# A change to a kernel

A Trainium2 kernel in Tile for eight cores. Each change is traced through the code before it is run; then its result is given, and at the end why.

## The inputs

From the reference program:

~~~python
kernel_name = 'mk_flamingo_gated_d1_seqx_r4_2591c2'
~~~

The reference program's inputs, by name, type and shape, before any split over the cores:

~~~text
x: bfloat16 [16, 256, 256]
ctx_1024: bfloat16 [16, 256, 256]
g_xattn: bfloat16 [1]
g_ffn: bfloat16 [1]
L0_xattn_Wq: bfloat16 [256, 256]
L0_xattn_bq: bfloat16 [256]
L0_xattn_Wk: bfloat16 [256, 256]
L0_xattn_bk: bfloat16 [256]
L0_xattn_Wv: bfloat16 [256, 256]
L0_xattn_bv: bfloat16 [256]
L0_xattn_Wo: bfloat16 [256, 256]
L0_xattn_bo: bfloat16 [256]
L0_ffn_Wr: bfloat16 [256, 8]
L0_ffn_br: bfloat16 [8]
L0_ffn_W1: bfloat16 [8, 256, 1024]
L0_ffn_b1: bfloat16 [8, 1024]
L0_ffn_W2: bfloat16 [8, 1024, 256]
L0_ffn_b2: bfloat16 [8, 256]
~~~

## The kernel

This version passes the check below.

~~~python
from concourse import mybir, bass
from concourse.masks import make_identity
from concourse.libnrt import PhysicalAddress, logical_to_physical_core_id
from concourse.kernels.custom_comms.operand import get_peer_info
BF = mybir.dt.bfloat16
F32 = mybir.dt.float32
I32 = mybir.dt.int32
U32 = mybir.dt.uint32
ACT = mybir.ActivationFunctionType
OP = mybir.AluOpType
AX = mybir.AxisListType
NU = 6
NT = 12
NCH = 4
def input_shard_spec():
    s = (("core_a", "core_b", "hbm"), None, None)
    return {"x": s, "ctx_1024": s}
def peer(arm, r):
    l = arm.logical - arm.logical % 8 + r
    return PhysicalAddress.from_phys(logical_to_physical_core_id(l, arm.pa.node_id), arm.pa.node_id)
def kernel(tc, ins, outs):
    nc = tc.nc
    V, S, G, T = nc.vector, nc.scalar, nc.gpsimd, nc.tensor
    with (
        tc.sbuf_pool(name="cst", bufs=1) as cp,
        tc.sbuf_pool(name="E", bufs=1) as ep,
        tc.sbuf_pool(name="wrk", bufs=2) as wp,
        tc.sbuf_pool(name="hbuf", bufs=3) as hp,
        tc.psum_pool(name="pH", bufs=2) as pH,
        tc.psum_pool(name="pM", bufs=2) as pM,
    ):
        pools = {}
        pS_cm = tc.psum_pool(name="pS", bufs=2)
        pools["S"] = pS_cm.__enter__()
        def big(name):
            return pools["S"].tile([128, 2, 512], F32, name=name, tag="S")
        def pg(name):
            return pools["G"].tile([128, 512], F32, name=name, tag="G")
        def ph(name, dt=F32):
            return pH.tile([128, 512 if dt == F32 else 1024], dt, name=name, tag="H")
        def pm(name, dt=F32):
            return pM.tile([128, 512 if dt == F32 else 1024], dt, name=name, tag="M")
        def ct(shape, dt, name):
            return cp.tile(shape, dt, name=name)
        ENG = mybir.EngineType
        sched = tc.manual_schedule(engines={ENG.PE, ENG.Activation, ENG.DVE, ENG.Pool, ENG.SP})
        sched.__enter__()
        warm = ct([128, 1], F32, "warm")
        V.memset(warm[:], 0.0)
        S.activation(warm[:], warm[:], ACT.Sqrt)
        zer = ct([128, 512], BF, "zer")
        V.memset(zer[:], 0.0)
        eps = ct([128, 1], F32, "eps")
        nh = ct([128, 2, 1], F32, "nh")
        V.memset(nh[:], -0.5)
        V.memset(eps[:], 1e-5)
        xin, cin = ins["x"], ins["ctx_1024"]
        x_sb = [ct([128, 2, 256], BF, "x_sb%d" % b) for b in range(2)]
        c_sb = [ct([128, 2, 256], BF, "c_sb%d" % b) for b in range(2)]
        W = {n: ct([128, 2, 256], BF, n) for n in ("Wq", "Wk", "Wv", "Wo")}
        def ldw(eng, n):
            eng.dma_start(out=W[n][:], in_=ins["L0_xattn_" + n][:, :].rearrange("(c p) n -> p c n", p=128))
        def ldx(eng, t, src, b):
            eng.dma_start(out=t[b][:], in_=src[b].rearrange("(h p) d -> p h d", p=128))
        brow = ct([4, 128], BF, "brow")
        gg = ct([128, 2], BF, "gg")
        bo = ct([1, 256], BF, "bo")
        Wr = ct([128, 2, 8], BF, "Wr")
        br = ct([128, 8], BF, "br")
        b1n = ct([8, 1024], BF, "b1n")
        b2n = ct([128, 256], BF, "b2n")
        G.memset(b2n[:], 0.0)
        ldx(nc.sync, x_sb, xin, 0)
        ldx(nc.scalar, c_sb, cin, 0)
        ldw(nc.scalar, "Wk")
        ldw(nc.sync, "Wq")
        ldw(nc.sync, "Wv")
        ldx(nc.sync, c_sb, cin, 1)
        ldx(nc.sync, x_sb, xin, 1)
        ldw(nc.sync, "Wo")
        W1 = ct([128, 8, 2, 1024], BF, "W1")
        W2 = ct([128, 8, 8, 256], BF, "W2")
        for e in range(8):
            nc.sync.dma_start(out=W1[:, e], in_=ins["L0_ffn_W1"][e].rearrange("(c p) h -> p c h", p=128))
            nc.sync.dma_start(out=W2[:, e], in_=ins["L0_ffn_W2"][e].rearrange("(c p) d -> p c d", p=128))
        ident = ct([128, 128], BF, "ident")
        ut = ct([128, 128], BF, "ut")
        pidx = ct([128, 1], I32, "pidx")
        io128i = ct([128, 128], I32, "io128i")
        G.memset(ident[:], 0.0)
        G.affine_select(out=ident[:], in_=ident[:], compare_op=OP.not_equal, fill=1.0, base=0, pattern=[[-1, 128]], channel_multiplier=1)
        G.iota(pidx[:], pattern=[[0, 1]], base=0, channel_multiplier=1)
        G.iota(io128i[:], pattern=[[1, 128]], base=0, channel_multiplier=0)
        G.memset(ut[:], 0.0)
        G.affine_select(out=ut[:], in_=ut[:], compare_op=OP.is_ge, fill=1.0, base=0, pattern=[[-1, 128]], channel_multiplier=1)
        nc.gpsimd.dma_start(out=brow[0:2, :], in_=ins["L0_xattn_bq"][:].rearrange("(a b) -> a b", a=2))
        nc.gpsimd.dma_start(out=brow[2:4, :], in_=ins["L0_xattn_bv"][:].rearrange("(a b) -> a b", a=2))
        nc.gpsimd.dma_start(out=gg[:, 0:1], in_=ins["g_xattn"][:].unsqueeze(0).broadcast_to([128, 1]))
        nc.gpsimd.dma_start(out=gg[:, 1:2], in_=ins["g_ffn"][:].unsqueeze(0).broadcast_to([128, 1]))
        nc.gpsimd.dma_start(out=bo[:], in_=ins["L0_xattn_bo"][:].unsqueeze(0))
        nc.gpsimd.dma_start(out=Wr[:], in_=ins["L0_ffn_Wr"][:, :].rearrange("(c p) n -> p c n", p=128))
        nc.gpsimd.dma_start(out=br[:], in_=ins["L0_ffn_br"][:].unsqueeze(0).broadcast_to([128, 8]))
        nc.gpsimd.dma_start(out=b1n[:], in_=ins["L0_ffn_b1"][:, :])
        nc.gpsimd.dma_start(out=b2n[0:8, :], in_=ins["L0_ffn_b2"][:, :])
        iom = ct([128, 128, 8], BF, "iom")
        io64 = ct([128, 64, NU], BF, "io64")
        G.tensor_scalar(iom[:], io128i[:].unsqueeze(2).broadcast_to([128, 128, 8]), -256.0, None, OP.add)
        G.tensor_copy(io64[:], io128i[:, 0:64].unsqueeze(2).broadcast_to([128, 64, NU]))
        pm16 = ct([128, 2], F32, "pm16")
        half = ct([128, 1], I32, "half")
        bqk = ct([128, 2], F32, "bqk")
        bvT = ct([128, 2], BF, "bvT")
        tbo = ct([128, 2, 256], BF, "tbo")
        row0 = ct([128, 128], BF, "row0")
        tboT = ct([128, 2], F32, "tboT")
        csn = ct([128, 8], F32, "csn")
        def consts1():
            V.tensor_single_scalar(half[:], pidx[:], 16, op=OP.bitwise_and)
            V.tensor_scalar(pm16[:, 1:2], half[:], 1.0 / 16, None, OP.mult)
            V.tensor_scalar(pm16[:, 0:1], pm16[:, 1:2], -1.0, 1.0, OP.mult, OP.add)
        def biases1():
            tpb = ph("tpb", BF)
            T.transpose(tpb[:, 0:4], brow[:], ident[0:4, 0:4])
            V.tensor_copy(bqk[:], tpb[:, 0:2])
            V.tensor_copy(bvT[:], tpb[:, 2:4])
        def biases2():
            p = ph("tbop")
            for k in range(2):
                T.matmul(p[0:1, 0:256], bvT[:, k:k + 1], W["Wo"][:, k], start=k == 0, stop=False)
            T.matmul(p[0:1, 0:256], ones[0:1, 0:1], bo[:], start=False, stop=True)
            for k in range(2):
                T.matmul(p[:, 256:264], ones[:], Wr[:, k], start=k == 0, stop=k == 1)
            for dk in range(2):
                ds_ = slice(dk * 128, dk * 128 + 128)
                for k in range(2):
                    T.matmul(p[:, 272 + dk:273 + dk], W["Wo"][:, k, ds_], bvT[:, k:k + 1], start=k == 0, stop=False)
                T.matmul(p[:, 272 + dk:273 + dk], bo[0:1, ds_], ones[0:1, 0:1], start=False, stop=True)
            V.tensor_scalar(tbo[0:1], p[0:1, 0:256].unsqueeze(1).broadcast_to([1, 2, 256]), tg[0:1, 0:1], None, OP.mult)
            V.tensor_scalar(csn[:], p[:, 256:264], -1.0, None, OP.mult)
            V.tensor_scalar(tboT[:], p[:, 272:274], tg[:, 0:1], None, OP.mult)
        def ln_stats(src, name):
            st = wp.tile([128, 2, 6], F32, name=name + "st", tag="st")
            mv = wp.tile([128, 2, 2], F32, name=name + "mv", tag="mv")
            for i in range(2):
                V.bn_stats(st[:, i], src(i))
            for i in range(2):
                V.bn_aggr(mv[:, i], st[:, i])
            return mv
        def ln_rstd(mv, name):
            t = wp.tile([128, 2, 1], F32, name=name + "t", tag="nt")
            z = wp.tile([128, 2, 1], F32, name=name + "z", tag="nz")
            a = wp.tile([128, 2, 1], F32, name=name + "a", tag="na")
            y = wp.tile([128, 2, 1], F32, name=name + "y", tag="ny")
            V.tensor_scalar(t[:], mv[:, :, 1:2], 1e-5, None, OP.add)
            if name == "l2":
                G.tensor_tensor(y[:], t[:], nh[:], OP.pow)
                yield y
                return
            V.tensor_scalar(y[:].bitcast(I32), t[:].bitcast(I32), -0.5, 1597463007.0, OP.mult, OP.add)
            V.tensor_scalar(z[:], t[:], -0.5, None, OP.mult)
            yield y
            for _ in range(2):
                V.tensor_tensor(a[:], y[:], y[:], OP.mult)
                yield y
                V.tensor_tensor(a[:], a[:], z[:], OP.mult)
                yield y
                V.scalar_tensor_tensor(y[:], a[:], 1.5, y[:], OP.add, OP.mult)
                yield y
        cT = [ct([128, 2, 256], BF, "cT%d" % b) for b in range(2)]
        xnb = ct([128, 2, 256], BF, "xnb")
        xnT = [ct([128, 2, 256], BF, "xnT%d" % b) for b in range(2)]
        qT = [ct([128, 2, 256], BF, "qT%d" % b) for b in range(2)]
        kT = [ct([128, 2, 2, 256], BF, "kT%d" % b) for b in range(2)]
        vp = [ct([128, 2, 16, 17], BF, "vp%d" % b) for b in range(2)]
        def tr_in(src):
            tp = ph("tp", BF)
            for k in range(2):
                for i in range(2):
                    T.transpose(tp[:, k * 256 + i * 128:k * 256 + i * 128 + 128], src[:, i, k * 128:k * 128 + 128], ident[:])
            return tp
        def evac(eng, dst, src):
            if eng is S:
                S.copy(dst, src)
            else:
                eng.tensor_copy(dst, src)
        def mmk(b, w, src, p):
            for m in range(2):
                for k in range(2):
                    T.matmul(p[m], W[w][:, k, m * 128:m * 128 + 128], src[b][:, k], start=k == 0, stop=k == 1)
        def evk(b, m, p, act):
            for par in range(2):
                if act:
                    S.activation(kT[b][:, par, m], p[m], ACT.Copy, scale=pm16[:, par:par + 1])
                else:
                    V.tensor_scalar(kT[b][:, par, m], p[m], pm16[:, par:par + 1], None, OP.mult)
        def evk2(b, pt, act):
            for par in range(2):
                o = kT[b][:, par].rearrange("p m t -> p (m t)")
                if act:
                    S.activation(o, pt, ACT.Copy, scale=pm16[:, par:par + 1])
                else:
                    V.tensor_scalar(o, pt, pm16[:, par:par + 1], None, OP.mult)
        def evq(b, m, p):
            V.tensor_scalar(qT[b][:, m], p[m], bqk[:, m:m + 1], None, OP.add)
        def mmv(b):
            p = ph("vps")
            for i in range(2):
                for k in range(2):
                    T.matmul(p[:, i * 256:i * 256 + 256], cT[b][:, k, i * 128:i * 128 + 128], W["Wv"][:, k], start=k == 0, stop=k == 1)
            return p
        def evv(b, p):
            V.tensor_scalar(vp[b][:, :, :, 0:16], p[:].rearrange("p (i h d) -> p i h d", i=2, d=16), tg[:, 0:1], None, OP.mult)
        def xnorm(b, mv1, rs1):
            xn = xnb
            for i in range(2):
                V.tensor_scalar(xn[:, i], x_sb[b][:, i], mv1[:, i, 0:1], rs1[:, i], OP.subtract, OP.mult)
            return xn
        E = [ep.tile([128, 2, 16, 256], BF, name="E%d" % b, tag="E%d" % b) for b in range(2)]
        spare = []
        def dm(n=2):
            for _ in range(n):
                T.matmul(spare[-1], zer[:, 0:128], zer[:, 0:240], start=True, stop=True)
        def score_tile(b, g, kc, nd=2):
            m, rp = g // 2, g % 2
            sp = big("sp")
            if nd < 0:
                for i in range(-nd):
                    T.matmul(sp[:, i], zer[:, 0:128], zer[:], start=True, stop=True)
            else:
                dm(nd)
            for par in range(2):
                for j in range(2):
                    r = 32 * (2 * rp + j)
                    T.matmul(sp[:, j, par * 256:par * 256 + 256], kT[b][r:r + 32, par, m, kc * 128:kc * 128 + 128],
                             qT[b][r:r + 32, m, :], start=True, stop=True, tile_position=(r, 0))
            S.activation(E[b][:, kc, g * 4:g * 4 + 4, :].rearrange("p h q -> p (h q)"),
                         sp[:].rearrange("p a b -> p (a b)"), ACT.Exp, scale=0.25)
        def av(b, o3, h, hd):
            for kc in range(2):
                T.matmul(o3[h][:, hd], E[b][:, kc, hd, h * 128:h * 128 + 128], vp[b][:, kc, hd], start=kc == 0, stop=kc == 1)
        def av_tile():
            t = pm("avp")
            spare.append(t[:, 272:512])
            return t[:, 0:272].rearrange("p (h d) -> p h d", d=17)
        tg = ct([128, 2], F32, "tg")
        x2 = [ct([128, 2, 256], F32, "x2%d" % b) for b in range(2)]
        mine = [ct([128, 256], BF, "mine%d" % c) for c in range(4)]
        x2Tb = ct([128, 2, 256], F32, "x2Tb")
        rdall = ct([128, 64], F32, "rdall")
        flag = ct([1, 1], I32, "flag")
        fs = ct([1, 16], F32, "fs")
        fr = ct([1, 8, 16], F32, "fr")
        def attn_tail(b, o3, d, pt):
            aos = []
            tp = pt("aot", BF)
            xp = ph("x2p")
            T.matmul(xp[:], row0[:], tbo[:].rearrange("p a d -> p (a d)"), start=True, stop=False)
            T.matmul(xp[:], ident[:], x_sb[b][:].rearrange("p h d -> p (h d)"), start=False, stop=False)
            aT = wp.tile([128, 2, 2, 128], BF, name="aT", tag="aT")
            rd = rdall[:, 32 * b:32 * b + 32].rearrange("p (h n o) -> p h n o", h=2, o=1)
            for h in range(2):
                V.reciprocal(rd[:, h], o3[h][:, :, 16:17])
            for h in range(2):
                ao = wp.tile([128, 16, 16], BF, name="ao", tag="ao")
                V.tensor_tensor(ao[:], o3[h][:, :, 0:16], rd[:, h].broadcast_to([128, 16, 16]), OP.mult)
                aos.append(ao[:].rearrange("p h d -> p (h d)"))
            yield 1
            for h in range(2):
                for k in range(2):
                    T.transpose(tp[:, k * 256 + h * 128:k * 256 + h * 128 + 128], aos[h][:, k * 128:k * 128 + 128], ident[:])
            V.tensor_copy(aT[:].rearrange("p k h t -> p (k h t)"), tp[:, 0:512])
            yield 1
            def wo():
                for h in range(2):
                    for k in range(2):
                        T.matmul(xp[:, h * 256:h * 256 + 256], aT[:, k, h], W["Wo"][:, k], start=False, stop=h + k == 2)
            if b == 1:
                wo()
                xts = [pt("x2Tp")[:, 0:256], ph("x2Tq")[:, 0:256]]
            else:
                xt = pt("x2Tp")
                xts = [xt[:, 0:256], xt[:, 256:512]]
            for dk in range(2):
                o = xts[dk]
                ds_ = slice(dk * 128, dk * 128 + 128)
                for k in range(2):
                    T.matmul(o, W["Wo"][:, k, ds_], aT[:, k].rearrange("p h t -> p (h t)"), start=k == 0, stop=False)
                for h in range(2):
                    T.matmul(o[:, h * 128:h * 128 + 128], x_sb[b][:, h, ds_], ident[:], start=False, stop=h == 1)
            st = wp.tile([128, 2, 6], F32, name="l2st", tag="st")
            mv = wp.tile([128, 2, 2], F32, name="l2mv", tag="mv")
            x2T = x2Tb
            if b == 0:
                xs = x2Tb[:].rearrange("p k t -> p (k t)").bitcast(BF).rearrange("p (s k t) -> p s k t", s=2, k=2)
                for dk in range(2):
                    V.tensor_scalar(xs[:, 0, dk], xts[dk], tboT[:, dk:dk + 1], None, OP.add)
                for dk in range(2):
                    V.scalar_tensor_tensor(xs[:, 1, dk], xts[dk], tboT[:, dk:dk + 1], xs[:, 0, dk], OP.add, OP.subtract)
                x2T = xs
            else:
                for i in range(2):
                    V.bn_stats(st[:, i], xp[:, i * 256:i * 256 + 256])
                for dk in range(2):
                    S.activation(x2T[:, dk], xts[dk], ACT.Identity, bias=tboT[:, dk:dk + 1])
                S.copy(x2[b][:].rearrange("p h d -> p (h d)"), xp[:])
            yield 1
            if b == 0:
                wo()
                for i in range(2):
                    V.bn_stats(st[:, i], xp[:, i * 256:i * 256 + 256])
                S.copy(x2[b][:].rearrange("p h d -> p (h d)"), xp[:])
            for i in range(2):
                V.bn_aggr(mv[:, i], st[:, i])
            yield 1
            for rs in ln_rstd(mv, "l2"):
                pass
            d["mv"], d["x2T"], d["rs"] = mv, x2T, rs
            yield 1
        UO = ct([128, 512], BF, "UO")
        ones = ct([128, 128], BF, "ones")
        U8 = ct([8, 3, 8], BF, "U8")
        io8 = ct([128, 8], U32, "io8")
        iof = ct([8, NT], F32, "iof")
        thr = ct([8, NU], F32, "thr")
        cB = ct([8, NT], F32, "cB")
        ecol = ct([8, 1], BF, "ecol")
        nbm = ct([128, 8, 8], F32, "nbm")
        def consts3():
            V.scalar_tensor_tensor(UO[:, 0:128], ident[:], -512.0, ut[:], OP.mult, OP.add)
            V.tensor_copy(io8[:], io128i[:, 0:8])
        def consts4():
            tp = ph("b1tp", BF)
            for c in range(8):
                T.transpose(tp[:, c * 8:c * 8 + 8], b1n[:, c * 128:c * 128 + 128], ident[0:8, 0:8])
            S.copy(nbm[:].rearrange("p c e -> p (c e)"), tp[:, 0:64])
        def consts5():
            G.tensor_copy(U8[:, 0], ut[0:8, 0:8])
            G.tensor_tensor(U8[:, 1], ut[0:8, 0:8], ident[0:8, 0:8], OP.add)
            G.tensor_scalar(U8[:, 2], ut[0:8, 0:8], 64.0, None, OP.mult)
            G.tensor_copy(iof[:], io128i[0:8, 0:NT])
            G.tensor_scalar(thr[:], iof[:, 0:NU], 64.0, 128.0, OP.mult, OP.add)
            G.tensor_scalar(cB[:], iof[:], -64.0, 640.0, OP.mult, OP.add)
            G.tensor_copy(ecol[:], pidx[0:8, :])
        Wrf = ct([128, 2, 8], F32, "Wrf")
        G.tensor_copy(Wrf[:], Wr[:])
        xh = [ct([128, 256], BF, "xh%d" % c) for c in range(4)]
        M = ct([128, 4, 2, 8], BF, "M")
        mx = ct([128, 4, 8], F32, "mx")
        P = [ct([128, 128, 8], BF, "P%d" % c) for c in range(4)]
        PU = ct([128, 4, 64, NU], BF, "PU")
        gt = [ct([128, 2, 8], BF, "gt%d" % b) for b in range(2)]
        gT = ct([128, 512], BF, "gT")
        G.memset(gT[:], 0.0)
        oh = ct([8, NT], BF, "oh")
        ui = ct([1, NT], I32, "ui")
        nbu = ct([128, 8, NT], F32, "nbu")
        wu = ct([128, 4, NT], BF, "wu")
        gu = ct([128, 4, NT], BF, "gu")
        xgq = [[ct([128, 512], BF, "xg%d%d" % (q, k)) for k in range(2)] for q in range(2)]
        xgu = [ct([128, 384], BF, "xgu%d" % k) for k in range(2)]
        GT = [ct([128, 8, 128], BF, "GT%d" % c) for c in range(4)]
        GU = [ct([128, 512], BF, "GU%d" % j) for j in range(3)]
        y = [ct([128, 256], BF, "y%d" % i) for i in range(11)]
        rkb = ct([8, 512], BF, "rkb")
        wmb = [ct([128, 2, 8], BF, "wm%d" % b) for b in range(2)]
        nub = ct([8, 1], BF, "nub")
        def logits(b, d):
            c0 = 2 * b
            mv, x2T, rs = d["mv"], d["x2T"], d["rs"]
            L = wp.tile([128, 2, 8], F32, name="L", tag="L")
            ix = wp.tile([128, 2, 8], U32, name="ix", tag="ix")
            lg = ph("lg")
            for h in range(2):
                if b == 0:
                    for i in range(4):
                        T.matmul(lg[:, h * 8:h * 8 + 8], x2T[:, i // 2, i % 2, h * 128:h * 128 + 128], Wr[:, i % 2], start=i == 0, stop=i == 3)
                else:
                    for k in range(2):
                        T.matmul(lg[:, h * 8:h * 8 + 8], x2T[:, k, h * 128:h * 128 + 128], Wrf[:, k], start=k == 0, stop=k == 1)
            yield 1
            for h in range(2):
                V.scalar_tensor_tensor(L[:, h], csn[:], mv[:, h, 0:1], lg[:, h * 8:h * 8 + 8], OP.mult, OP.add)
            for h in range(2):
                V.scalar_tensor_tensor(L[:, h], L[:, h], rs[:, h], br[:], OP.mult, OP.add)
            for h in range(2):
                V.max(mx[:, c0 + h], L[:, h])
            for h in range(2):
                V.max_index(ix[:, h], mx[:, c0 + h], L[:, h])
            V.tensor_tensor(M[:, c0:c0 + 2], io8[:].unsqueeze(1).unsqueeze(1).broadcast_to([128, 2, 2, 8]),
                            ix[:, :, 0:2].unsqueeze(3).broadcast_to([128, 2, 2, 8]), OP.is_equal)
            nmr = wp.tile([128, 2, 1], F32, name="nmr", tag="nmr")
            V.scalar_tensor_tensor(nmr[:], mv[:, :, 0:1], -1.0, rs[:], OP.mult, OP.mult)
            for h in range(2):
                if b == 1:
                    S.activation(xh[c0 + h][:], x2[b][:, h], ACT.Identity, scale=rs[:, h], bias=nmr[:, h])
                else:
                    G.tensor_scalar(xh[c0 + h][:], x2[b][:, h], mv[:, h, 0:1], rs[:, h], OP.subtract, OP.mult)
            yield 1
        def ranks(b):
            c0 = 2 * b
            wmt = ph("wmt")
            for h in range(2):
                o = wmt[:, h * 8:h * 8 + 8]
                for k in range(2):
                    T.matmul(o, UO[:, 0:128], M[:, c0 + h, k], start=k == 0, stop=c0 + h == 0 and k == 1)
                for c in range(c0 + h):
                    for k in range(2):
                        T.matmul(o, ones[:], M[:, c, k], start=False, stop=c == c0 + h - 1 and k == 1)
            yield 1
            wm = wmb[b]
            V.tensor_scalar(wm[:], wmt[:, 0:16].rearrange("p (h e) -> p h e", h=2), 256.0, None, OP.add)
            yield 1
            for q in range(2):
                es = slice(4 * q, 4 * q + 4)
                for h in range(2):
                    V.tensor_tensor(P[c0 + h][:, :, es], iom[:, :, es], wm[:, h, es].unsqueeze(1).broadcast_to([128, 128, 4]), OP.is_equal)
                    yield 1
        def gather_mm(gps, cs, qs=(0, 1), ks=(0, 1)):
            for q in qs:
                for k in ks:
                    for c in cs:
                        T.matmul(gps[q][k][:], xh[c][:, k * 128:k * 128 + 128], P[c][:, :, 4 * q:4 * q + 4].rearrange("p s e -> p e s"),
                                 start=c == 0, stop=c == 3)
        def gather_ev(gps, q):
            V.tensor_copy(xgq[q][0][:], gps[q][0][:])
            S.copy(xgq[q][1][:], gps[q][1][:])
        def tables():
            st = ph("stp")
            for c in range(4):
                for k in range(2):
                    T.matmul(st[0:8, 8:9], M[:, c, k], ones[:, 0:1], start=c + k == 0, stop=c + k == 4)
            yield 1
            cm = wp.tile([8, NU], F32, name="cm", tag="cm")
            V.tensor_scalar(cm[:], thr[:], st[0:8, 8:9], None, OP.is_lt)
            yield 1
            nu = wp.tile([8, 1], F32, name="nu", tag="nu")
            V.tensor_reduce(nu[:], cm[:], AX.X, OP.add)
            yield 1
            V.tensor_copy(nub[:], nu[:])
            yield 1
            for v in range(3):
                T.matmul(st[0:8, v:v + 1], U8[:, v], nub[:], start=True, stop=True)
            yield 1
            se = wp.tile([8, 3], F32, name="se", tag="se")
            V.tensor_copy(se[:], st[0:8, 0:3])
            lt = wp.tile([8, NT], F32, name="lt", tag="lt")
            V.tensor_scalar(lt[:], iof[:], se[:, 1:2], None, OP.is_lt)
            V.scalar_tensor_tensor(oh[:], iof[:], se[:, 0:1], lt[:], OP.is_ge, OP.mult)
            yield 1
            st2 = ph("stq")
            T.matmul(st2[0:1, 0:NT], ecol[:], oh[:], start=True, stop=True)
            V.tensor_copy(ui[:], st2[0:1, 0:NT])
            yield 1
            rk = ph("rk", BF)
            for c in range(4):
                T.transpose(rk[0:8, c * 128:c * 128 + 128], wmb[c // 2][:, c % 2], ident[:])
            B = wp.tile([8, NT], BF, name="B", tag="B")
            V.scalar_tensor_tensor(B[:], cB[:], se[:, 2:3], oh[:], OP.add, OP.mult)
            V.tensor_copy(rkb[:], rk[0:8, 0:512])
            yield 1
            yield 1
            for c in range(4):
                o = st2[:, 64 + c * NT:64 + (c + 1) * NT]
                T.matmul(o, rkb[:, c * 128:c * 128 + 128], oh[:], start=True, stop=False)
                T.matmul(o, ones[0:8, :], B[:], start=False, stop=True)
            for c in range(8):
                T.matmul(st2[:, 128 + c * NT:128 + c * NT + NT], b1n[:, c * 128:c * 128 + 128], oh[:], start=True, stop=True)
            V.tensor_scalar(wu[:], st2[:, 64:64 + 4 * NT].rearrange("p (h c) -> p h c", h=4), -512.0, None, OP.add)
            V.tensor_copy(nbu[:], st2[:, 128:128 + 8 * NT].rearrange("p (c u) -> p c u", u=NT))
            yield 1
        def fetch(u0, wub):
            for j in range(NU):
                r = nc.sync.value_load(ui[0:1, u0 + j:u0 + j + 1], min_val=0, max_val=7)
                nc.sync.dma_start(out=wub[j][:, 0:2048].rearrange("p (c h) -> p c h", c=2),
                                  in_=ins["L0_ffn_W1"][bass.ds(r, 1)].rearrange("o (c p) h -> p (o c) h", p=128))
                nc.sync.dma_start(out=wub[j][:, 2048:4096].rearrange("p (c d) -> p c d", c=8),
                                  in_=ins["L0_ffn_W2"][bass.ds(r, 1)].rearrange("o (c p) d -> p (o c) d", p=128))
        def unit_gather(u0):
            V.tensor_tensor(PU[:], io64[:].unsqueeze(1).broadcast_to([128, 4, 64, NU]),
                            wu[:, :, u0:u0 + NU].unsqueeze(2).broadcast_to([128, 4, 64, NU]), OP.is_equal)
            yield 1
            yield 1
            for k in range(2):
                gp = pm("gp")
                for c in range(4):
                    T.matmul(gp[:, 0:64 * NU], xh[c][:, k * 128:k * 128 + 128], PU[:, c].rearrange("p s e -> p e s"), start=c == 0, stop=c == 3)
                evac((V, S)[k], xgu[k][:], gp[:, 0:64 * NU])
                yield 1
        def gates(b):
            c0 = 2 * b
            cs = slice(c0, c0 + 2)
            dd = wp.tile([128, 2, 1], F32, name="dd", tag="dd")
            V.tensor_tensor(dd[:], mx[:, cs, 1:2], mx[:, cs, 0:1], OP.subtract)
            ee = wp.tile([128, 2, 1], F32, name="ee", tag="ee")
            S.activation(ee[:], dd[:], ACT.Exp)
            yield 1
            gk = wp.tile([128, 2, 2], F32, name="gk", tag="gk")
            V.tensor_scalar(gk[:, :, 0:1], ee[:], 1.0, None, OP.add)
            V.reciprocal(gk[:, :, 0:1], gk[:, :, 0:1])
            yield 1
            V.tensor_scalar(gk[:, :, 0:1], gk[:, :, 0:1], tg[:, 1:2], None, OP.mult)
            V.tensor_tensor(gk[:, :, 1:2], gk[:, :, 0:1], ee[:], OP.mult)
            yield 1
            gm = wp.tile([128, 2, 2, 8], F32, name="gm", tag="gm")
            V.tensor_tensor(gm[:], M[:, cs], gk[:].unsqueeze(3).broadcast_to([128, 2, 2, 8]), OP.mult)
            V.tensor_tensor(gt[b][:], gm[:, :, 0], gm[:, :, 1], OP.add)
            yield 1
        def pgate(cs):
            for c in cs:
                G.tensor_tensor(P[c][:], P[c][:], gt[c // 2][:, c % 2].unsqueeze(1).broadcast_to([128, 128, 8]), OP.mult)
        def gates2(u0=0):
            tpg = ph("tpg", BF)
            for c in range(4):
                T.transpose(tpg[0:8, c * 128:c * 128 + 128], gt[c // 2][:, c % 2], ident[:])
            S.copy(gT[0:8, :], tpg[0:8, 0:512])
            yield 1
            gp = ph("gup")
            for c in range(4):
                T.matmul(gp[:, c * NT:c * NT + NT], gT[0:8, c * 128:c * 128 + 128], oh[:], start=True, stop=True)
            S.copy(gu[:], gp[:, 0:4 * NT].rearrange("p (h c) -> p h c", h=4))
            pugate(u0)
            yield 1
        def pugate(u0):
            G.tensor_tensor(PU[:], PU[:], gu[:, :, u0:u0 + NU].unsqueeze(2).broadcast_to([128, 4, 64, NU]), OP.mult)
        def trans_main(cs):
            for c in cs:
                tp = ph("gtp", BF)
                for i in range(8):
                    T.transpose(tp[:, i * 128:i * 128 + 128], P[c][:, :, i], ident[:])
                S.copy(GT[c][:].rearrange("p i t -> p (i t)"), tp[:])
                yield 1
        def trans_unit():
            for j in range(NU // 2):
                tp = ph("gtp", BF)
                for c in range(4):
                    o = tp[:, c * 128:c * 128 + 128]
                    T.transpose(o[0:64], PU[:, c, :, 2 * j], ident[:])
                    T.transpose(o[64:128], PU[:, c, :, 2 * j + 1], ident[:], tile_position=(0, 64))
                S.copy(GU[j][:], tp[:, 0:512])
                yield 1
        def relu_bias(eng, dst, src, bias):
            for i, (d, x, bb) in enumerate(zip(dst, src, bias)):
                if eng is S:
                    S.activation(d, x, ACT.Relu, bias=bb)
                else:
                    V.tensor_scalar(d, x, bb, 0.0, OP.add, OP.max)
        def moe_main():
            pend = None
            for e in range(9):
                hs = None
                if e < 8:
                    hs = hp.tile([128, 8, 128], BF, name="hs", tag="hs128")
                    for q in range(2):
                        hps = pg("hps")
                        for i in range(4):
                            for k in range(2):
                                c = 4 * q + i
                                T.matmul(hps[:, i * 128:i * 128 + 128], W1[:, e, k, c * 128:c * 128 + 128],
                                         xgq[e // 4][k][:, e % 4 * 128:e % 4 * 128 + 128], start=k == 0, stop=k == 1)
                        relu_bias((V, S)[q], [hs[:, 4 * q + i] for i in range(4)], [hps[:, i * 128:i * 128 + 128] for i in range(4)],
                                  [nbm[:, 4 * q + i, e:e + 1] for i in range(4)])
                        if q == 0 and pend is not None:
                            yp = pm("yp")
                            for c in range(4):
                                T.matmul(yp[:, 0:256], pend[:, c], W2[:, e - 1, c], start=c == 0, stop=False)
                        yield 1
                if pend is not None:
                    if e == 8:
                        yp = pm("yp")
                    for c in range(4 if e < 8 else 0, 8):
                        T.matmul(yp[:, 0:256], pend[:, c], W2[:, e - 1, c], start=c == 0, stop=c == 7)
                    S.copy(y[e - 1][:], yp[:, 0:256])
                    yield 1
                pend = hs
        def moe_units(u0, wub):
            pend = None
            for j in range(NU // 2 + 1):
                hss = None
                if j < NU // 2:
                    hss = []
                    hst = hp.tile([128, 2, 8, 64], BF, name="hsu", tag="hs128")
                    for t in range(2):
                        u = 2 * j + t
                        hs = hst[:, t]
                        hps = pg("hps")
                        for c in range(8):
                            for k in range(2):
                                T.matmul(hps[:, c * 64:c * 64 + 64], wub[u][:, k * 1024 + c * 128:k * 1024 + c * 128 + 128],
                                         xgu[k][:, u * 64:u * 64 + 64], start=k == 0, stop=k == 1)
                        relu_bias((V, S)[t], [hs[:, c] for c in range(8)], [hps[:, c * 64:c * 64 + 64] for c in range(8)],
                                  [nbu[:, c, u0 + u:u0 + u + 1] for c in range(8)])
                        hss.append(hs)
                        yield 1
                if pend is not None:
                    yp = pm("yp")
                    for c in range(8):
                        for t in range(2):
                            kw = {"tile_position": (0, 64)} if t else {}
                            T.matmul(yp[64 * t:64 * t + 64, 0:256], pend[t][:, c], wub[2 * j - 2 + t][:, 2048 + c * 256:2304 + c * 256],
                                     start=c == 0, stop=c == 7, **kw)
                    S.copy(y[7 + j][:], yp[:, 0:256])
                    yield 1
                pend = hss
        def gtab(i, c):
            return GT[c][:, i] if i < 8 else GU[i - 8][:, c * 128:c * 128 + 128]
        def comb(c):
            op = pg("outp")
            o = op[:, 0:256]
            T.matmul(o, gT[:, c * 128:c * 128 + 128], b2n[:], start=True, stop=False)
            for i in range(11):
                T.matmul(o, gtab(i, c), y[i][:], start=False, stop=i == 10)
            V.tensor_tensor(mine[c][:], o, x2[c // 2][:, c % 2], OP.add)
        def guard():
            t1 = x2Tb[:, 0, 0:64]
            cn = wp.tile([128, 1], F32, name="gcn", tag="gcn")
            cb = wp.tile([128, 1], BF, name="gcb", tag="gcb")
            f1 = wp.tile([1, 1], F32, name="gf1", tag="gf1")
            V.tensor_scalar(t1, rdall[:], 1e-30, None, OP.is_ge)
            yield 1
            V.scalar_tensor_tensor(t1, rdall[:], 1e20, t1, OP.is_le, OP.mult)
            yield 1
            V.tensor_reduce(cn[:], t1, AX.X, OP.add)
            yield 1
            V.tensor_copy(cb[:], cn[:])
            yield 1
            yield 1
            fp = ph("gfp")
            T.matmul(fp[0:1, 0:1], cb[:], ones[:, 0:1], start=True, stop=True)
            T.matmul(fp[0:1, 1:2], nub[:], ones[0:8, 0:1], start=True, stop=True)
            yield 1
            V.tensor_scalar(f1[:], fp[0:1, 0:1], 8191.5, None, OP.is_lt)
            V.scalar_tensor_tensor(fs[:, 0:1], fp[0:1, 1:2], NU + 0.5, f1[:], OP.is_gt, OP.max)
            yield 1
        def exact_attention(b):
            E[b] = ep.tile([128, 2, 16, 256], BF, name="Ex%d" % b, tag="E%d" % b)
            o3 = [av_tile(), av_tile()]
            for g in range(4):
                for i in range(4):
                    hd = 4 * g + i
                    m, r, par = hd // 8, hd % 8 // 2, hd % 2
                    for h in range(2):
                        qp = ph("xs")
                        T.matmul(qp[:, 0:256], qT[b][32 * r:32 * r + 32, m, h * 128:h * 128 + 128], kT[b][32 * r:32 * r + 32, par, m, :],
                                 start=True, stop=True, tile_position=(32 * r, 0))
                        nm = wp.tile([128, 1], F32, name="nm", tag="nm")
                        V.tensor_reduce(nm[:], qp[:, 0:256], AX.X, OP.max)
                        V.tensor_scalar(nm[:], nm[:], -0.25, None, OP.mult)
                        ex = xnb[:, h]
                        S.activation(ex, qp[:, 0:256], ACT.Exp, bias=nm[:], scale=0.25)
                        tp = ph("xt", BF)
                        for kc in range(2):
                            T.transpose(tp[:, kc * 128:kc * 128 + 128], ex[:, kc * 128:kc * 128 + 128], ident[:])
                        V.tensor_copy(E[b][:, :, hd, h * 128:h * 128 + 128], tp[:, 0:256].rearrange("p (k q) -> p k q", k=2))
                AVb(b, o3, g)
            return o3
        def exact_path():
            for b in range(2):
                d = {}
                run(attn_tail(b, exact_attention(b), d, pm))
                run(logits(b, d))
                run(ranks(b))
                run(gates(b))
            gps = [[pg("gps"), pg("gps")], [pg("gps"), pg("gps")]]
            gather_mm(gps, (0, 1, 2, 3))
            gather_ev(gps, 0)
            gather_ev(gps, 1)
            run(tables())
            pgate((0, 1, 2, 3))
            run(moe_main())
            run(trans_main((0, 1, 2, 3)))
            for u0 in (NU, 0):
                wub = units_alloc()
                fetch(u0, wub)
                run(unit_gather(u0))
                run(gates2(u0))
                run(trans_unit())
                run(moe_units(u0, wub))
                if u0:
                    for c in range(4):
                        op = pg("outp")
                        for i in range(8, 11):
                            T.matmul(op[:, 0:256], gtab(i, c), y[i][:], start=i == 8, stop=i == 10)
                        V.tensor_tensor(x2[c // 2][:, c % 2], op[:, 0:256], x2[c // 2][:, c % 2], OP.add)
            for c in range(4):
                comb(c)
        wub2 = ct([128, 2, 4096], BF, "wub2")
        def units_alloc():
            w = []
            for b in range(2):
                t = ep.tile([128, 2, 4096], BF, name="wub%d" % b, tag="E%d" % b)
                w += [t[:, 0], t[:, 1]]
            return w + [wub2[:, 0], wub2[:, 1]]
        def run(g):
            for _ in g:
                pass
        def weave(a, b, na=1, nb=1):
            da = db = False
            while not (da and db):
                for _ in range(na):
                    if not da and next(a, 0) == 0:
                        da = True
                for _ in range(nb):
                    if not db and next(b, 0) == 0:
                        db = True
        def chain(*gs):
            for g in gs:
                for _ in g:
                    yield 1
        wps = pm("warmps")
        def dummy(n, t=wps):
            for _ in range(n):
                T.matmul(t[:, 0:512], zer[:, 0:128], zer[:], start=True, stop=True)
        consts1()
        consts5()
        V.memset(fs[:], 0.0)
        V.memset(ones[:], 1.0)
        for b in range(2):
            V.memset(vp[b][:, :, :, 16:17], 1.0)
        V.memset(UO[:, 128:512], 1.0)
        G.memset(tbo[:], 0.0)
        G.memset(row0[:], 0.0)
        G.memset(row0[0:1, :], 1.0)
        dummy(5)
        mv = ln_stats(lambda i: x_sb[0][:, i], "l1")
        tp = tr_in(c_sb[0])
        S.copy(cT[0][:].rearrange("p k t -> p (k t)"), tp[:, 0:512])
        sd = wp.tile([128, 2, 1], F32, name="sd", tag="sd")
        S.activation(sd[:], mv[:, :, 1:2], ACT.Sqrt, bias=eps[:])
        S.activation(warm[:], warm[:], ACT.Exp)
        rs = wp.tile([128, 2, 1], F32, name="rs0", tag="rs0")
        V.reciprocal(rs[:], sd[:])
        xn = xnorm(0, mv, rs)
        dummy(1)
        kt = big("kp")
        pk = [kt[:, m, 0:256] for m in range(2)]
        mmk(0, "Wk", cT, pk)
        for m in range(2):
            evk(0, m, pk, True)
        dummy(1)
        tp = tr_in(xn)
        V.tensor_copy(xnT[0][:].rearrange("p k t -> p (k t)"), tp[:, 0:512])
        biases1()
        dummy(1)
        qt = big("qp")
        pq = [qt[:, m, 0:256] for m in range(2)]
        mmk(0, "Wq", xnT, pq)
        for m in range(2):
            evq(0, m, pq)
        S.activation(tg[:, 0:1], gg[:, 0:1], ACT.Tanh)
        S.activation(tg[:, 1:2], gg[:, 1:2], ACT.Tanh)
        d0, d1 = {}, {}
        def AVb(b, o3, g):
            for hd in range(4 * g, 4 * g + 4):
                for h in range(2):
                    av(b, o3, h, hd)
        def halves(p):
            return [p[:, 0:256], p[:, 256:512]]
        spare.append(wps[:, 0:240])
        score_tile(0, 0, 0, 2)
        p = mmv(0)
        mv = ln_stats(lambda i: x_sb[1][:, i], "l1")
        evv(0, p)
        score_tile(0, 0, 1, 2)
        tp = tr_in(c_sb[1])
        V.tensor_copy(cT[1][:].rearrange("p k t -> p (k t)"), tp[:, 0:512])
        score_tile(0, 1, 0, 2)
        rg = ln_rstd(mv, "l1")
        for _ in range(3):
            rs = next(rg)
        pk = ph("kp1")
        mmk(1, "Wk", cT, halves(pk))
        evk2(1, pk[:], False)
        score_tile(0, 1, 1, 3)
        for rs in rg:
            pass
        xn = xnorm(1, mv, rs)
        o0 = [av_tile(), av_tile()]
        AVb(0, o0, 0)
        score_tile(0, 2, 0, 3)
        score_tile(0, 2, 1, 3)
        tp = tr_in(xn)
        V.tensor_copy(xnT[1][:].rearrange("p k t -> p (k t)"), tp[:, 0:512])
        AVb(0, o0, 1)
        score_tile(0, 3, 0, 2)
        pq = ph("qp1")
        mmk(1, "Wq", xnT, halves(pq))
        for m in range(2):
            evq(1, m, halves(pq))
        score_tile(0, 3, 1, 3)
        AVb(0, o0, 2)
        p = mmv(1)
        evv(1, p)
        score_tile(1, 0, 0, 4)
        biases2()
        consts3()
        score_tile(1, 0, 1, 3)
        AVb(0, o0, 3)
        t0 = attn_tail(0, o0, d0, ph)
        next(t0)
        score_tile(1, 1, 0, -1)
        o1 = [av_tile(), av_tile()]
        next(t0)
        score_tile(1, 1, 1, 3)
        next(t0)
        score_tile(1, 2, 0, 2)
        AVb(1, o1, 0)
        next(t0)
        score_tile(1, 2, 1, 2)
        next(t0)
        l0 = logits(0, d0)
        next(l0)
        AVb(1, o1, 1)
        score_tile(1, 3, 0, 4)
        next(l0)
        score_tile(1, 3, 1, 6)
        AVb(1, o1, 2)
        r0 = ranks(0)
        consts4()
        dm(1)
        next(r0)
        next(r0)
        next(r0)
        next(r0)
        dm(2)
        AVb(1, o1, 3)
        t1 = attn_tail(1, o1, d1, pm)
        next(t1)
        pS_cm.__exit__(None, None, None)
        pG_cm = tc.psum_pool(name="pG", bufs=4)
        pools["G"] = pG_cm.__enter__()
        gps = [[pg("gps"), pg("gps")], [pg("gps"), pg("gps")]]
        g0 = gates(0)
        next(g0)
        gather_mm(gps, (0, 1), (0,), (0,))
        next(t1)
        next(r0)
        next(r0)
        gather_mm(gps, (0, 1), (0,), (1,))
        next(t1)
        next(t1)
        next(t1)
        l1 = logits(1, d1)
        next(l1)
        gather_mm(gps, (0, 1), (1,))
        run(g0)
        pgate((0, 1))
        next(l1)
        fill = pm("fill")
        dummy(1, fill)
        r1 = ranks(1)
        next(r1)
        dummy(2, fill)
        next(r1)
        next(r1)
        next(r1)
        gather_mm(gps, (2, 3), (0,))
        next(r1)
        next(r1)
        gather_ev(gps, 0)
        tb = tables()
        next(tb)
        gather_mm(gps, (2, 3), (1,))
        next(tb)
        next(tb)
        next(tb)
        next(tb)
        tm = trans_main((0, 1))
        next(tm)
        next(tb)
        gather_ev(gps, 1)
        mm = moe_main()
        next(mm)
        next(tb)
        next(mm)
        wub = units_alloc()
        fetch(0, wub)
        next(tm)
        g1 = gates(1)
        next(g1)
        next(mm)
        next(g1)
        next(mm)
        next(g1)
        next(tb)
        run(g1)
        pgate((2, 3))
        weave(mm, chain(tb, unit_gather(0), gates2(), trans_main((2, 3)), trans_unit(), guard()), 1, 1)
        run(moe_units(0, wub))
        for c in range(4):
            comb(c)
        sched.__exit__(None, None, None)
        O = outs[0][:, :, :].rearrange("(r b) (h p) d -> p r (b h) d", r=8, p=128)
        def gather_out(flags):
            allt_ = ep.tile([128, 4, 8, 256], BF, name="allt", tag="E0")
            allt = [allt_[:, c] for c in range(4)]
            sh = [allt_[:]] + ([fr[:]] if flags else [])
            with tc.collective(replica_groups=[list(range(8))], sems=NCH + flags, shared_outs=sh) as cc:
                if flags:
                    cc.remote_dma_broadcast_einops(fr[:], fs[:], remote_sem=cc.sems[NCH], repeat="R p f -> S p R f")
                for arm in tc.SwitchCoreId([ENG.Pool, ENG.SP, ENG.Activation], n=512):
                    r = arm.logical % 8
                    tgt = peer(arm, 0)
                    if r == 0:
                        cc.wait_entry_barrier(synchronizes=[allt_[:]])
                        tot = sum(bin(get_peer_info(peer(arm, i), tgt).peer_dma_mask).count("1") for i in range(1, 8))
                        for c in range(NCH):
                            nc.gpsimd.dma_start(out=O[:, 0, c], in_=mine[c][:])
                        for c in range(NCH):
                            cc.wait_inc(cc.sems[c], tot, acquire=[allt[c]])
                            (nc.scalar if c % 2 else nc.sync).dma_start(out=O[:, 1:8, c], in_=allt[c][:, 1:8])
                        continue
                    pi = get_peer_info(arm.pa, tgt)
                    for c in range(NCH):
                        cc.remote_dma(allt[c][:, r], mine[c][:], remote_sem=cc.sems[c], pid=pi.peer_pid,
                                      routing_id=pi.peer_routing_id, dma_engine_mask=pi.peer_dma_mask)
                if flags:
                    cc.wait_inc(cc.sems[NCH], 16, acquire=[fr[:]])
        gather_out(1)
        V.tensor_reduce(flag[:], fr[:].rearrange("p r f -> p (r f)"), AX.X, OP.max)
        fv = nc.values_load(flag[0:1, 0:1], min_val=0, max_val=1)
        with tc.If(fv > 0, preferred_fallthrough_block=False):
            exact_path()
            gather_out(0)
        pG_cm.__exit__(None, None, None)
~~~

## The check

Each version is built for the chip and then run in the instruction-level simulator with its race detector on. The run must end, and the outputs must be finite and agree with the reference within bounds. A version can fail by a data race, a semaphore race, a deadlock, NaN or inf, wrong values, a read of memory that it has not written, or a refusal by the build. The simulator fills memory that was never written with NaN and refuses most reads of bytes that still belong to an earlier tile. Tile gives a tile its slot at its first write; tiles of one tag take their slots in the order in which the code first writes them, while other ready work may be reordered; a deadlock over slots is found when the kernel is built.

## Change 1, to the kernel above

~~~diff
--- before.py
+++ after.py
@@ -47,7 +47,7 @@
         sched.__enter__()
         warm = ct([128, 1], F32, "warm")
         V.memset(warm[:], 0.0)
-        S.activation(warm[:], warm[:], ACT.Sqrt)
+        S.activation(warm[:], warm[:], ACT.Exp)
         zer = ct([128, 512], BF, "zer")
         V.memset(zer[:], 0.0)
         eps = ct([128, 1], F32, "eps")
@@ -95,17 +95,8 @@
         G.affine_select(out=ut[:], in_=ut[:], compare_op=OP.is_ge, fill=1.0, base=0, pattern=[[-1, 128]], channel_multiplier=1)
         nc.gpsimd.dma_start(out=brow[0:2, :], in_=ins["L0_xattn_bq"][:].rearrange("(a b) -> a b", a=2))
         nc.gpsimd.dma_start(out=brow[2:4, :], in_=ins["L0_xattn_bv"][:].rearrange("(a b) -> a b", a=2))
-        nc.gpsimd.dma_start(out=gg[:, 0:1], in_=ins["g_xattn"][:].unsqueeze(0).broadcast_to([128, 1]))
-        nc.gpsimd.dma_start(out=gg[:, 1:2], in_=ins["g_ffn"][:].unsqueeze(0).broadcast_to([128, 1]))
-        nc.gpsimd.dma_start(out=bo[:], in_=ins["L0_xattn_bo"][:].unsqueeze(0))
-        nc.gpsimd.dma_start(out=Wr[:], in_=ins["L0_ffn_Wr"][:, :].rearrange("(c p) n -> p c n", p=128))
-        nc.gpsimd.dma_start(out=br[:], in_=ins["L0_ffn_br"][:].unsqueeze(0).broadcast_to([128, 8]))
-        nc.gpsimd.dma_start(out=b1n[:], in_=ins["L0_ffn_b1"][:, :])
-        nc.gpsimd.dma_start(out=b2n[0:8, :], in_=ins["L0_ffn_b2"][:, :])
         iom = ct([128, 128, 8], BF, "iom")
         io64 = ct([128, 64, NU], BF, "io64")
-        G.tensor_scalar(iom[:], io128i[:].unsqueeze(2).broadcast_to([128, 128, 8]), -256.0, None, OP.add)
-        G.tensor_copy(io64[:], io128i[:, 0:64].unsqueeze(2).broadcast_to([128, 64, NU]))
         pm16 = ct([128, 2], F32, "pm16")
         half = ct([128, 1], I32, "half")
         bqk = ct([128, 2], F32, "bqk")
@@ -724,11 +715,19 @@
         mv = ln_stats(lambda i: x_sb[0][:, i], "l1")
         tp = tr_in(c_sb[0])
         S.copy(cT[0][:].rearrange("p k t -> p (k t)"), tp[:, 0:512])
-        sd = wp.tile([128, 2, 1], F32, name="sd", tag="sd")
-        S.activation(sd[:], mv[:, :, 1:2], ACT.Sqrt, bias=eps[:])
-        S.activation(warm[:], warm[:], ACT.Exp)
         rs = wp.tile([128, 2, 1], F32, name="rs0", tag="rs0")
-        V.reciprocal(rs[:], sd[:])
+        te = wp.tile([128, 2, 1], F32, name="te0", tag="te0")
+        V.tensor_scalar(te[:], mv[:, :, 1:2], 1e-5, None, OP.add)
+        G.tensor_tensor(rs[:], te[:], nh[:], OP.pow)
+        nc.gpsimd.dma_start(out=gg[:, 0:1], in_=ins["g_xattn"][:].unsqueeze(0).broadcast_to([128, 1]))
+        nc.gpsimd.dma_start(out=gg[:, 1:2], in_=ins["g_ffn"][:].unsqueeze(0).broadcast_to([128, 1]))
+        nc.gpsimd.dma_start(out=bo[:], in_=ins["L0_xattn_bo"][:].unsqueeze(0))
+        nc.gpsimd.dma_start(out=Wr[:], in_=ins["L0_ffn_Wr"][:, :].rearrange("(c p) n -> p c n", p=128))
+        nc.gpsimd.dma_start(out=br[:], in_=ins["L0_ffn_br"][:].unsqueeze(0).broadcast_to([128, 8]))
+        nc.gpsimd.dma_start(out=b1n[:], in_=ins["L0_ffn_b1"][:, :])
+        nc.gpsimd.dma_start(out=b2n[0:8, :], in_=ins["L0_ffn_b2"][:, :])
+        G.tensor_scalar(iom[:], io128i[:].unsqueeze(2).broadcast_to([128, 128, 8]), -256.0, None, OP.add)
+        G.tensor_copy(io64[:], io128i[:, 0:64].unsqueeze(2).broadcast_to([128, 64, NU]))
         xn = xnorm(0, mv, rs)
         dummy(1)
         kt = big("kp")
@@ -805,23 +804,24 @@
         score_tile(1, 2, 0, 2)
         AVb(1, o1, 0)
         next(t0)
-        score_tile(1, 2, 1, 2)
         next(t0)
         l0 = logits(0, d0)
         next(l0)
+        score_tile(1, 2, 1, 2)
+        next(l0)
         AVb(1, o1, 1)
         score_tile(1, 3, 0, 4)
-        next(l0)
-        score_tile(1, 3, 1, 6)
-        AVb(1, o1, 2)
         r0 = ranks(0)
-        consts4()
-        dm(1)
         next(r0)
         next(r0)
         next(r0)
         next(r0)
-        dm(2)
+        score_tile(1, 3, 1, 6)
+        AVb(1, o1, 2)
+        next(r0)
+        next(r0)
+        consts4()
+        dm(3)
         AVb(1, o1, 3)
         t1 = attn_tail(1, o1, d1, pm)
         next(t1)
@@ -833,23 +833,23 @@
         next(g0)
         gather_mm(gps, (0, 1), (0,), (0,))
         next(t1)
-        next(r0)
-        next(r0)
         gather_mm(gps, (0, 1), (0,), (1,))
+        run(g0)
         next(t1)
         next(t1)
         next(t1)
+        gather_mm(gps, (0, 1), (1,))
         l1 = logits(1, d1)
         next(l1)
-        gather_mm(gps, (0, 1), (1,))
-        run(g0)
         pgate((0, 1))
         next(l1)
+        tm = trans_main((0, 1))
         fill = pm("fill")
         dummy(1, fill)
         r1 = ranks(1)
         next(r1)
-        dummy(2, fill)
+        next(tm)
+        dummy(1, fill)
         next(r1)
         next(r1)
         next(r1)
@@ -864,8 +864,6 @@
         next(tb)
         next(tb)
         next(tb)
-        tm = trans_main((0, 1))
-        next(tm)
         next(tb)
         gather_ev(gps, 1)
         mm = moe_main()
~~~

### Trace

1. Hunks in order.
 - (a) The `warm` activation changes from Sqrt to Exp.
 - (b) Seven Pool-queue DMAs (`gg` twice, `bo`, `Wr`, `br`, `b1n`, `b2n`) and the builds of `iom` and `io64` leave the constants section.
 - (c) After the first `tr_in`, `rs` comes from `te` (new tag `te0`) and a Pool `pow` with `nh`. Tag `sd`, the Sqrt and the second warm Exp go. The nine lines from (b) reappear here.
 - (d) `t0`, `l0`, `r0` steps and `consts4` are reordered around `score_tile(1, 2, 1)` to `(1, 3, 1)`; tag H of `pH`.
 - (e) The remaining `r0` steps, `run(g0)`, the q=1 gather and `tm = trans_main((0, 1))` move; `pG` banks, tag H, `P`, `GT`.
 - (f) The old place of `tm` goes.

2. Hunk (a): `warm` is memset to 0.0 first, so Exp reads written bytes and gives 1.0. Removing the later Exp on `warm` takes no result away, since nothing else reads `warm`.

3. Hunk (c), the `rs` path. `nh` is [128,2,1], written by `V.memset(nh[:], -0.5)`. `te` is [128,2,1] F32, `mv[:, :, 1:2]` has the same shape, and all operands of the `pow` lie in SBUF, so Pool may read them. Pow of (var + 1e-5) to -0.5 is the same reciprocal square root. `xnorm` then reads `rs[:, i]` after its write. The shapes agree.

4. Each moved DMA needs its first reader checked.
 - `gg`: read by the two Tanh lines after the `evq` loop, later than the new place.
 - `bo`: read in `biases2()`, later.
 - `br`: read in `logits`, later.
 - `b1n`: read in `consts4()` and `tables`, later.
 - `b2n`: `G.memset(b2n[:], 0.0)` stays early, the DMA to rows 0..7 follows it, and `comb` reads last.
 - `iom`: read in `ranks`; `io64`: read in `unit_gather`. Both are later, and `io128i` is built early.

5. `Wr` has two kinds of reader. The matmuls in `biases2` (`Wr[:, k]`) and in `logits(0, d0)` come later. The other is a bare statement, not inside a function: `G.tensor_copy(Wrf[:], Wr[:])`, directly under `Wrf = ct([128, 2, 8], F32, "Wrf")`. Does it run before the moved DMA?
 - The statement sits before `xh = [...]`, before `def logits`, and so before the `consts1()` call.
 - The moved `nc.gpsimd.dma_start(out=Wr[:], ...)` stands after `dummy(5)`, `ln_stats` and `tr_in(c_sb[0])`.
 - So in traced order the copy comes first, and no earlier line writes `Wr`: its only writer is that DMA.

6. Could a dependency save it? Tile orders a read after writes already traced; a write traced later only gains a write-after-read edge, which makes the DMA wait for the copy. Pool is also listed in `manual_schedule`, and both instructions are issued on Pool, copy first. The copy therefore reads 128 x 2 x 8 BF elements of `Wr` that nothing has written. A tile without a first write has no slot at all at that point. In the simulator never-written bytes are NaN, and `Wrf` feeds `T.matmul(lg..., x2T[:, k, ...], Wrf[:, k], ...)` for b = 1. This does not close.

7. Hunk (d), `r0` trips. `ranks` yields six times: after the matmuls, after `wm`, then four `P` steps (q0 h0, q0 h1, q1 h0, q1 h1). Four `next(r0)` then two give all six. The q=0 gather reads `P[c][:, :, 0:4]`, which is complete. `t0` is advanced five times before `logits(0, d0)`, so `d0` is filled. Tag H with two slots: `xp` is read out in `t0` step four, then `lg`, `wmt` and `b1tp` follow one after another, each drained by the next step. No cycle is seen.

8. Hunk (e). `gather_mm(gps, (0, 1), (1,))` precedes `pgate((0, 1))`, so the gather reads ungated `P`. `run(g0)` now precedes `pgate`, which needs `gt[0]`. `next(tm)` comes after `pgate`, so its transposes take gated `P[0]`. With `wmt` of `r1` in one H slot, `gtp` takes the other and is drained by `S.copy(GT[c]...)`. `gather_mm(gps, (2, 3), ...)` does not touch `P[0]`. This is consistent.

9. Weighing: the reordering in (d) and (e) holds. The moved `Wr` load leaves `Wrf`'s copy ahead of the only write of its source, on every schedule. The failure is expected as a read of unwritten memory, met early, before any NaN in an output. The less likely alternative is that the build stops on the slotless read and counts it as a refusal.

Verdict before the run: it reads memory that it has not written, or goes out of bounds (chance of passing: 3 in 100).

### Result

The version read memory that it had not written, or went out of bounds.

~~~text
concourse.bass_interp.WorkerFailure: Worker process crashed during simulation: 1 (exit code 1), 2 (exit code 1), 3 (exit code 1), 4 (exit code 1), 5 (exit code 1), 6 (exit code 1), 7 (exit code 1), 8 (exit code 1)
Worker 1 raised RuntimeError: Attempt to read data for sbuf tensor Wr_137 (id: 21) accessed memory that's uninitialized
(The other workers' errors are in this exception's `raised`, and on stderr.)
~~~

## Trying a fix

Steps 5 and 6 found it: `Wr_137` is the tile `Wr`, read by the bare Pool copy into `Wrf` before the load that change 1 moved behind `tr_in(c_sb[0])`. All eight workers stop, since every core runs that copy. Moving the copy behind the load keeps the load where the change put it.

~~~diff
--- before.py
+++ after.py
@@ -334,5 +334,4 @@
             G.tensor_copy(ecol[:], pidx[0:8, :])
         Wrf = ct([128, 2, 8], F32, "Wrf")
-        G.tensor_copy(Wrf[:], Wr[:])
         xh = [ct([128, 256], BF, "xh%d" % c) for c in range(4)]
         M = ct([128, 4, 2, 8], BF, "M")
@@ -729,4 +728,5 @@
         G.tensor_scalar(iom[:], io128i[:].unsqueeze(2).broadcast_to([128, 128, 8]), -256.0, None, OP.add)
         G.tensor_copy(io64[:], io128i[:, 0:64].unsqueeze(2).broadcast_to([128, 64, NU]))
+        G.tensor_copy(Wrf[:], Wr[:])
         xn = xnorm(0, mv, rs)
         dummy(1)
~~~

The copy now follows the only write of `Wr`, so Tile makes it wait for the load. `Wrf` is first read in `logits` for b = 1, well later, and no tile is added. `gg`, `bo`, `br`, `b1n`, `b2n`, `iom` and `io64` have no earlier reader. What remains is a second fault hidden in the reordered `r0` and `tm` steps; tag H recounts to at most two live tiles there, so a pass is likely. Chance of passing: 90 in 100.

The patched version passed the check.

The run confirms that copying `Wr` into `Wrf` behind the load closes the fault, and that the reordered steps of hunks (d) and (e) pass with the rest of the change; the patched version was not run on a chip. The patch cures the fault and gives up no part of the change. No run tested those hunks alone. Any later place on Pool before `logits(1, d1)`, such as behind `xnorm(0, mv, rs)`, would also put the copy after the load.

## Why change 1 failed

The deciding rule, read before first write, comes from the code's order. In the kernel before the change the `Wr` DMA stood earlier than the copy, so the copy had a true dependency on the load.

A chip would be harmed (not run): the copy would put whatever bytes SBUF held into `Wrf`, which feeds the router matmuls of `logits(1, d1)`, so that half's logits and expert choice would rest on those bytes.

The trace in hindsight. The verdict before the run was right. Steps 5 and 6 decided it.

One side claim in step 6 does not lead to a build refusal: "A tile without a first write has no slot at all at that point." The message names an sbuf tensor with uninitialized memory, so the build gave it a place and the run reached the read. This settles step 9's alternative of a build refusal.

Recounted and sound: six yields in `ranks`, five `next(t0)` before `logits(0, d0)`, nine moved lines. The patched version leaves the order of hunks (d) and (e) alone and passes, which bears out steps 7 and 8 for this check.

To carry over. When a write, such as a DMA load, is moved later in a Tile kernel, list every reader of its destination in code order, bare statements between function definitions included, and check that each reader that needs its data still follows it.
